# A change to a kernel

A Trainium2 kernel in raw Bass. Each change is traced through the code before it is run; then its result is given, and at the end why.

## The inputs

From the reference program:

~~~python
kernel_name = 'mk_flamingo_gated_d1_seqx_r8_60bf08'
~~~

The reference program's inputs, by name, type and shape:

~~~text
x: float32 [8, 128, 512]
ctx_4096: float32 [8, 128, 512]
g_xattn: float32 [1]
g_ffn: float32 [1]
L0_xattn_Wq: float32 [4096, 512]
L0_xattn_Wk: float32 [1024, 512]
L0_xattn_Wv: float32 [1024, 512]
L0_xattn_Wd: float32 [512, 4096]
L0_ffn_gate_q: int32 [1792, 512]
L0_ffn_gate_absmax: float32 [14336]
L0_ffn_up_q: int32 [1792, 512]
L0_ffn_up_absmax: float32 [14336]
L0_ffn_down_q: int32 [512, 1792]
L0_ffn_down_absmax: float32 [14336]
~~~

## The kernel

This version passes the check below. Parts that the changes do not touch are left out, as marked.

~~~python
from contextlib import ExitStack
import concourse.bass as bass
from concourse import mybir
ALU = mybir.AluOpType
ACT = mybir.ActivationFunctionType
F32 = mybir.dt.float32
F32R = mybir.dt.float32r
I32 = mybir.dt.int32
AX_X = mybir.AxisListType.X
P = 128
B, S, D = 8, 128, 512
TOK = B * S
HALF = TOK // 2
KT = D // P
NG, NE = 8, 4
M = 1792
MT = M // P
# ... lines 18 to 39 stand in the diff
    (12, 13): (0.12190712988376617, -0.16882582008838654),
# ... lines 41 to 44 left out
    (6, 7): (0.09105003625154495, 0.0),
# ... lines 46 to 53 stand in the diff
def flamingo(nc, x, ctx_t, gates, w_groups, ff_q, ff_absmax, out):
    ff_w = nc.dram_tensor("ff_dequantised", (P, FF), F32, kind="Internal").ap()
    with ExitStack() as stack:
        def sb(name, shape, dt=F32, on=None):
            return (on or stack).enter_context(nc.sbuf_tensor(name, shape, dt))
        def sem(name):
            return stack.enter_context(nc.semaphore(name))
        banks = [stack.enter_context(nc.psum_tensor(f"bank{i}", [P, D], F32)) for i in range(8)]
        proj_ps, s_ps, t_ps, o_ps, y_ps = banks[0:2], banks[2:4], banks[4], banks[5], banks[6:8]
        g_ps, u_ps = (banks[2:4], banks[6:8]), (banks[4:6], banks[0:2])
        xs = sb("xs", [P, B, D])
        ln_hi = sb("ln_hi", [P, KT, TOK], F32R)
        ln_lo = sb("ln_lo", [P, KT, TOK], F32R)
        xn = [sb(f"xn{i}", [P, D]) for i in range(2)]
        ident = sb("ident", [P, P])
# ... lines 69 to 77 left out
        attn = ExitStack()
        ctx_hi = sb("ctx_hi", [P, KT, TOK], F32R, attn)
        ctx_lo = sb("ctx_lo", [P, KT, TOK], F32R, attn)
        w_raw = [sb(f"w_raw{i}", [P, PIECE], F32, attn) for i in range(2)]
        w_hi = sb("w_hi", [P, W_G], F32R, attn)
        w_lo = sb("w_lo", [P, W_G], F32R, attn)
        k_hi = sb("k_hi", [P, TOK], F32R, attn)
# ... lines 85 to 92 stand in the diff
        rinv = [sb(f"rinv{i}", [P, NE], F32, attn) for i in range(2)]
# ... lines 94 to 107 stand in the diff
        gu_hi = [sb(f"gu_hi{i}", [P, 2, KT, P], F32R, ffs) for i in range(2)]
        gu_lo = [sb(f"gu_lo{i}", [P, 2, KT, P], F32R, ffs) for i in range(2)]
        silu = [sb(f"silu{i}", [P, HALF], F32, ffs) for i in range(2)]
        dn_raw = [sb(f"dn_raw{i}", [P, D], F32, ffs) for i in range(2)]
        h = sb("h", [P, MT, TOK], F32, ffs)
        dn_hi = [sb(f"dn_hi{i}", [P, D], F32R, ffs) for i in range(2)]
        dn_lo = [sb(f"dn_lo{i}", [P, D], F32R, ffs) for i in range(2)]
# ... lines 115 to 121 stand in the diff
        dn_in = [sem(f"dn_in{i}") for i in range(2)]
        out_done = sem("out_done")
        ident_zero, ident_done, mask_zero, mask_done = sem("ident_zero"), sem("ident_done"), sem("mask_zero"), sem("mask_done")
        half_set, line_at_set, gate_done = sem("half_set"), sem("line_at_set"), sem("gate_done")
        stats_done, mv_done, eps_done, rstd_done = sem("stats_done"), sem("mv_done"), sem("eps_done"), sem("rstd_done")
        xn_done, ln_turned, ln_hi_done, ln_split = sem("xn_done"), sem("ln_turned"), sem("ln_hi_done"), sem("ln_split")
        ctx_hi_done, ctx_split = sem("ctx_hi_done"), sem("ctx_split")
        w_hi_done, w_split = sem("w_hi_done"), sem("w_split")
        proj_done, proj_hi, proj_split = sem("proj_done"), sem("proj_hi"), sem("proj_split")
        s_done, s_masked, max_done, bias_done = sem("s_done"), sem("s_masked"), sem("max_done"), sem("bias_done")
        exp_done, rinv_done, norm_done = sem("exp_done"), sem("rinv_done"), sem("norm_done")
        t_done, pt_hi_done, pt_split = sem("t_done"), sem("pt_hi_done"), sem("pt_split")
        o_done, ot_hi_done, ot_split = sem("o_done"), sem("ot_hi_done"), sem("ot_split")
        y_done, y_added = sem("y_done"), sem("y_added")
        qc_done, act_lines, pool_lines = sem("qc_done"), sem("act_lines"), sem("pool_lines")
        env_step, env_done, w_scaled = sem("env_step"), sem("env_done"), sem("w_scaled")
# ... lines 138 to 140 left out
        down_done, fin_ready, fin_done = sem("down_done"), sem("fin_ready"), sem("fin_done")
        def f32(ap):
            return ap.bitcast(F32)
        def flat(tile):
            return tile[:, :, :].rearrange("p a b -> p (a b)")
        def flat4(tile):
            return tile[:, :, :, :].rearrange("p a k m -> p (a k m)")
# ... lines 148 to 179 stand in the diff
            else:
                dve.wait_ge(x_in[b], 16)
            nc.vector.bn_stats(stats[:, b, :], xs[:, b, :]).then_inc(stats_done, 1)
            dve.wait_ge(stats_done, done + b + 1)
            nc.vector.bn_aggr(mv[:, b, :], stats[:, b, :]).then_inc(mv_done, 1)
            dve.wait_ge(mv_done, done + b + 1)
            nc.vector.tensor_scalar(eps_var[:, b:b + 1], mv[:, b, 1:2], EPS, None, ALU.add).then_inc(eps_done, 1)
        def ln_power(pool, done, b):
            pool.wait_ge(eps_done, done + b + 1)
            nc.gpsimd.tensor_tensor(rstd[:, b:b + 1], eps_var[:, b:b + 1], minus_half[:, b:b + 1], ALU.pow).then_inc(rstd_done, 1)
        def ln_norm(dve, done, b):
            dve.wait_ge(rstd_done, done + b + 1)
            wait_past(dve, ln_turned, done + b - 1)
            nc.vector.tensor_scalar(xn[b % 2][:, :], xs[:, b, :], mv[:, b, 0:1], rstd[:, b:b + 1],
                                    ALU.subtract, ALU.mult).then_inc(xn_done, 1)
        def ln_turn(pe, done, b):
# ... lines 196 to 219 stand in the diff
            def load_absmax(c):
                for i in range(2):
                    sp.dma_start(absmax[64 * i:64 * (i + 1), :],
                                 ff_absmax[i, bass.ds(c * CH, CH)].partition_broadcast(64)).then_inc(absmax_in, 16)
            def store(c):
                sp.wait_ge(w_scaled, c + 1)
                sp.dma_start(ff_w[:, bass.ds(c * CH, CH)], w_out[:, :]).then_inc(w_stored, 16)
# ... lines 227 to 230 left out
            with sp.Fori(0, CHUNKS - 3) as c:
# ... lines 232 to 243 stand in the diff
                sp.dma_start(gu_raw[i][:, :], ff_w[:, bass.ds(j * FF_J, 2 * D)]).then_inc(gu_in[i], 16)
            def load_dn(j, i, free):
# ... lines 246 to 254 stand in the diff
            with sp.Fori(1, MT // 2) as jj:
                for i in range(2):
                    load_dn(jj * 2 + i, i, True)
            for b in range(B):
                sp.wait_ge(fin_done, b + 1)
                sp.dma_start(out[b], xs[:, b, :]).then_inc(out_done, 16)
            sp.wait_ge(out_done, 16 * B)
        @block.gpsimd
# ... lines 263 to 269 stand in the diff
                nc.gpsimd.tensor_tensor(lo, raw, f32(piece(p, w_raw, w_hi)[1]), ALU.subtract).then_inc(w_split, 1)
            def next_w(g, p, last):
# ... lines 272 to 278 stand in the diff
                                        ALU.mult).then_inc(norm_done, 1)
            def scale(c, i, ahead):
                pool.wait_ge(qc_done, c + (1 + ahead))
                pool.wait_ge(absmax_in, (c + 1) * 32)
                wait_past(pool, w_stored, c * 16)
# ... lines 284 to 315 stand in the diff
            pool.wait_ge(ident_zero, 1)
            nc.gpsimd.affine_select(out=ident[:, :], in_=ident[:, :], compare_op=ALU.not_equal, fill=1.0, base=0,
                                    pattern=[[-1, P]], channel_multiplier=1).then_inc(ident_done, 1)
            pool.wait_ge(mask_zero, 1)
# ... lines 320 to 344 stand in the diff
            with pool.Fori(0, MT // 2) as jj:
                for i in range(2):
# ... lines 347 to 375 stand in the diff
                for key in ACT_LINES:
                    fn = ACT.Relu if key == (8, 9) else ACT.Identity
# ... lines 378 to 414 stand in the diff
                for b in range(B):
                    slot(g, b, False)
            def high_gu(j, i, pair):
                act.wait_ge(gu_in[i], (pair + 1) * 16)
# ... lines 419 to 427 stand in the diff
                    wait_past(act, h_done, 2 * j + (t - 1))
                    nc.scalar.activation(silu[t][:, :], g_ps[i][t][:, :], ACT.Silu).then_inc(silu_done, 1)
            def down_parts(jj, i):
# ... lines 431 to 433 left out
                nc.scalar.activation(dn_hi[i][:, :], dn_raw[i][:, :], ACT.Copy).then_inc(dn_hi_done, 1)
# ... lines 435 to 447 left out
            with act.Fori(1, MT // 2) as jj:
                for i in range(2):
# ... lines 450 to 458 stand in the diff
                nc.vector.tensor_tensor(prob[i][:, :, :], s_ps[i][:, :].rearrange("p (e k) -> p e k", e=NE),
                                        mask[:, :].unsqueeze(1).to_broadcast([P, NE, P]), ALU.add).then_inc(s_masked, 1)
# ... lines 461 to 463 left out
                nc.vector.tensor_scalar(bias[i][:, :], bias[i][:, :], -SCALE, None, ALU.mult).then_inc(bias_done, 1)
# ... lines 465 to 476 stand in the diff
                                               ALU.mult, ALU.add).then_inc(y_added, 1)
# ... lines 478 to 489 stand in the diff
                nc.vector.tensor_tensor(low[:, :], low[:, :], line[i][4, 5][:, :], ALU.min).then_inc(env_step, 1)
                dve.wait_ge(env_step, c * 6 + 3)
                nc.vector.tensor_tensor(up[:, :], up[:, :], line[i][12, 13][:, :], ALU.max).then_inc(env_step, 1)
                dve.wait_ge(env_step, c * 6 + 4)
                nc.vector.scalar_tensor_tensor(low[:, :], q_c[i][:, :], LINE[6, 7][0], low[:, :],
# ... lines 495 to 550 stand in the diff
                slot(0, b, False)
# ... lines 552 to 558 stand in the diff
                for i in range(2):
# ... lines 560 to 575 left out
        def _(pe):
            def product(dst, terms):
                for i, (a_hi, a_lo, b_hi, b_lo) in enumerate(terms):
                    nc.tensor.matmul(dst, a_hi, b_lo, start=(i == 0), stop=False)
# ... lines 580 to 608 stand in the diff
                wait_past(pe, pt_split, n)
                for e in range(NE):
                    mm = nc.tensor.transpose(t_ps[:, e * P:(e + 1) * P], prob[i][:, e, :], ident[:, :])
                mm.then_inc(t_done, 1)
# ... lines 613 to 656 stand in the diff
                for b in range(B):
                    slot(g, b, False)
            for b in range(B + Y_LAG):
                slot(NG - 1, b, True)
            def hidden_tile(i, a, t):
                cols = slice(t * HALF, (t + 1) * HALF)
                product((g_ps, u_ps)[a][i][t][:, :], [(gu_hi[i][:, a, k, :], gu_lo[i][:, a, k, :], ln_hi[:, k, cols], ln_lo[:, k, cols])
                                                      for k in range(KT)]).then_inc((g_done, u_done)[a], 1)
# ... lines 665 to 670 left out
# ... lines 671 to 679 stand in the diff
# ... lines 680 to 685 left out
            def down(jj, first, last):
                for i in range(2):
# ... lines 688 to 690 left out
                    for b in range(B):
# ... lines 692 to 694 left out
                        mm = nc.tensor.matmul(banks[b][:, :], h_hi[i][:, toks], dn_hi[i][:, :], start=False, stop=(last and i == 1))
# ... lines 696 to 703 left out
_INS = ['x', 'ctx_4096', 'g_xattn', 'g_ffn', 'L0_xattn_Wq', 'L0_xattn_Wk', 'L0_xattn_Wv', 'L0_xattn_Wd',
        'L0_ffn_gate_q', 'L0_ffn_gate_absmax', 'L0_ffn_up_q', 'L0_ffn_up_absmax', 'L0_ffn_down_q', 'L0_ffn_down_absmax']
def lay_out(x, ctx_4096, g_xattn, g_ffn, L0_xattn_Wq, L0_xattn_Wk, L0_xattn_Wv, L0_xattn_Wd,
# ... lines 707 to 713 stand in the diff
    gu_absmax = [a.reshape(MT, P, KT, 2).transpose(3, 0, 2, 1).reshape(2, MT, D) for a in (L0_ffn_gate_absmax, L0_ffn_up_absmax)]
    down_absmax = L0_ffn_down_absmax.reshape(D, MT, 2).transpose(2, 1, 0)
# ... lines 716 to 734 left out
~~~

## The check

Each version is built for the chip and then run in the instruction-level simulator with its race detector on. The run must end, and the outputs must be finite and agree with the reference within bounds. A version can fail by a data race, a semaphore race, a deadlock, NaN or inf, wrong values, a read of memory that it has not written, or a refusal by the build. The simulator fills memory that was never written with NaN and refuses most reads of bytes that still belong to an earlier tile.

## Change 1, to the kernel above

~~~diff
--- before.py
+++ after.py
@@ -18,22 +18,28 @@
 SCALE = float(P) ** -0.5
 EPS = 1e-5
 MASKED = -3.0e38
-W_Q = KT * NE * P
-W_KV = 2 * KT * P
+W_QH = KT * 2 * P
+W_K = KT * P
 W_D = NE * D
-W_G = W_KV + W_Q + W_D
-PIECE = (W_Q + W_KV) // 2
-PIECES = 4
-PIECE_COLS = ((W_Q + W_KV, W_D // 2), (W_Q + W_KV + W_D // 2, W_D // 2), (0, PIECE), (PIECE, PIECE))
+W_G = 2 * W_QH + 2 * W_K + W_D
+PIECE_COLS = ((W_G - W_D, W_D // 2), (W_G - W_D // 2, W_D // 2), (2 * W_QH, W_K), (2 * W_QH + W_K, W_K), (0, W_QH), (W_QH, W_QH))
+PIECES, PIECES_AHEAD = 6, 4
+PIECE = W_D // 2
+FIRST_PIECES = (4, 5, 2, 3)
+PIECES_AT = {2: (0, 1), 3: (2,), 4: (3,), 5: (4,), 6: (5,)}
 FF_J = 3 * D
 FF = MT * FF_J
 CHUNKS = NG * B
 CH = FF // CHUNKS
+T_LAG, O_LAG, Y_LAG, TURN_LAG = 1, 2, 3, 5
 LN_T = B
-T_LAG, O_LAG, Y_LAG, ADD_LAG, TURN_LAG = 1, 2, 3, 4, 6
-PROJ_AT = {1: (0,), 2: (1,), 3: (2, 3, 4, 5), 7: (6, 7, 8, 9, 10, 11)}
-PROJ, PROJ_OWN, PROJ_AHEAD = 12, 6, 6
-CHUNKS_AT = {1: (0,), 2: (1,), 3: (2, 3), 4: (4,), 7: (5, 6, 7)}
+TILES = (("q", 1, 0), ("k", 1), ("q", 1, 1), ("v", 1), ("q", 2, 0), ("v", 2), ("q", 2, 1), ("v", 3), ("q", 3, 0), ("q", 3, 1),
+         ("k", 0), ("q", 0, 0), ("v", 0), ("q", 0, 1))
+TILES_AT = ((0, 1), (2, 3), (4, 5), (6, 7), (8,), (9, 10), (11, 12), (13,))
+PROJ, PROJ_AHEAD = len(TILES), 4
+PROJ_OWN = PROJ - PROJ_AHEAD
+FIRST_TILES = (11, 13, 10, 12)
+PAIR = 2 * P
 LINE = {
     (8, 9): (0.08134990185499191, -0.001769605907611549),
     (10, 11): (0.0918029248714447, -0.029296472668647766),
@@ -46,8 +52,12 @@
 }
 ACT_LINES = ((8, 9), (14, 15), (0, 1), (10, 11))
 POOL_LINES = ((2, 3), (4, 5), (12, 13))
-def proj_tiles(b, last):
-    return tuple(n for n in PROJ_AT.get(b, ()) if n < PROJ_OWN or not last)
+def tile_no(*tile):
+    return TILES.index(tile)
+def slot_tiles(b, last):
+    return tuple(n for n in (TILES_AT[b] if b < B else ()) if n < PROJ_OWN or not last)
+def second_tile(b, last):
+    return slot_tiles(b - 1, last)[1:] if b else ()
 def wait_past(engine, semaphore, count):
     if not isinstance(count, int) or count > 0:
         engine.wait_ge(semaphore, count)
@@ -85,8 +95,8 @@
         k_lo = sb("k_lo", [P, TOK], F32R, attn)
         v_hi = sb("v_hi", [P, B, P], F32R, attn)
         v_lo = sb("v_lo", [P, B, P], F32R, attn)
-        q_hi = sb("q_hi", [P, NE, HALF], F32R, attn)
-        q_lo = sb("q_lo", [P, NE, HALF], F32R, attn)
+        q_hi = sb("q_hi", [P, 2, NE, PAIR], F32R, attn)
+        q_lo = sb("q_lo", [P, 2, NE, PAIR], F32R, attn)
         prob = [sb(f"prob{i}", [P, NE, P], F32, attn) for i in range(2)]
         bias = [sb(f"bias{i}", [P, NE], F32, attn) for i in range(2)]
         rsum = [sb(f"rsum{i}", [P, NE], F32, attn) for i in range(2)]
@@ -94,14 +104,14 @@
         q_raw = sb("q_raw", [P, CH], I32, attn)
         absmax = sb("absmax", [P, CH], F32, attn)
         q_c = [sb(f"q_c{i}", [P, CH], F32, attn) for i in range(2)]
-        line = [{k: sb(f"line{k[0]}_{i}", [P, CH], F32, attn) for k in LINE if k != (6, 7)} for i in range(2)]
         w_out = sb("w_out", [P, CH], F32, attn)
         with ExitStack() as first:
             ctx_raw = sb("ctx_raw", [P, KT, TOK], F32, first)
-        pt_hi = [sb(f"pt_hi{i}", [P, NE, P], F32R, attn) for i in range(2)]
-        pt_lo = [sb(f"pt_lo{i}", [P, NE, P], F32R, attn) for i in range(2)]
-        ot_hi = [sb(f"ot_hi{i}", [P, NE, P], F32R, attn) for i in range(2)]
-        ot_lo = [sb(f"ot_lo{i}", [P, NE, P], F32R, attn) for i in range(2)]
+        line = [{k: sb(f"line{k[0]}_{i}", [P, CH], F32, attn) for k in LINE if k != (6, 7)} for i in range(2)]
+        pt_hi = sb("pt_hi", [P, NE, P], F32R, attn)
+        pt_lo = sb("pt_lo", [P, NE, P], F32R, attn)
+        ot_hi = sb("ot_hi", [P, NE, P], F32R, attn)
+        ot_lo = sb("ot_lo", [P, NE, P], F32R, attn)
         attn.close()
         ffs = ExitStack()
         gu_raw = [sb(f"gu_raw{i}", [P, 2 * D], F32, ffs) for i in range(2)]
@@ -115,7 +125,7 @@
         h_hi = [sb(f"h_hi{i}", [P, TOK], F32R, ffs) for i in range(2)]
         h_lo = [sb(f"h_lo{i}", [P, TOK], F32R, ffs) for i in range(2)]
         ffs.close()
-        x_in, ctx_in, gates_in = [sem(f"x_in{b}") for b in range(B)], sem("ctx_in"), sem("gates_in")
+        x_in, ctx_in, gates_in = [sem(f"x_in{b}") for b in range(B)], [sem(f"ctx_in{k}") for k in range(KT)], sem("gates_in")
         w_in = [sem(f"w_in{i}") for i in range(2)]
         q_in, absmax_in, w_stored = sem("q_in"), sem("absmax_in"), sem("w_stored")
         gu_in = [sem(f"gu_in{i}") for i in range(2)]
@@ -148,32 +158,40 @@
         def h_cols(j, t=None):
             at, n = (j * TOK, TOK) if t is None else (j * TOK + t * HALF, HALF)
             return h[:, :, :].rearrange("p j t -> p (j t)")[:, bass.ds(at, n)]
+        def wq(w, kt, e):
+            at = e // 2 * W_QH + (kt * 2 + e % 2) * P
+            return w[:, at:at + P]
         def wk(w, kt):
-            return w[:, W_Q + kt * P:W_Q + (kt + 1) * P]
+            return w[:, 2 * W_QH + kt * P:2 * W_QH + (kt + 1) * P]
         def wv(w, kt):
-            return w[:, W_Q + (KT + kt) * P:W_Q + (KT + kt + 1) * P]
-        def wq(w, kt, e):
-            at = kt * NE * P + e * P
-            return w[:, at:at + P]
+            return w[:, 2 * W_QH + W_K + kt * P:2 * W_QH + W_K + (kt + 1) * P]
         def wd(w, e):
-            at = W_KV + W_Q + e * D
+            at = W_G - W_D + e * D
             return w[:, at:at + D]
+        def proj_src(n, bank):
+            return bank[:, 0:PAIR] if TILES[n][0] == "v" else bank[:, :]
         def proj_dst(n, v, k, q):
-            if n < 2:
-                return v[:, n * 4:(n + 1) * 4, :].rearrange("p b d -> p (b d)")
-            if n < 10:
-                return q[:, (n - 2) % 4, :]
-            return k[:, (n - 10) * HALF:(n - 9) * HALF]
+            kind, at = TILES[n][:2]
+            if kind == "v":
+                return v[:, at * 2:(at + 1) * 2, :].rearrange("p b d -> p (b d)")
+            if kind == "k":
+                return k[:, at * HALF:(at + 1) * HALF]
+            heads = TILES[n][2] * 2
+            return q[:, at % 2, heads:heads + 2, :].rearrange("p e t -> p (e t)")
+        def made(g, n):
+            return g * PROJ + (PROJ_AHEAD + n)
         def nproj(g, n):
             return g * PROJ + (PROJ_AHEAD + n + 1)
         def npiece(g, p):
-            return g * PIECES + (p + 3)
+            return g * PIECES + (PIECES_AHEAD + p - 1)
         def piece(p, raw, w):
             at, n = PIECE_COLS[p]
             return raw[p % 2][:, 0:n], w[:, at:at + n]
         def batch_of(g, b, lag):
             n = g * B + (b - lag)
             return None if isinstance(n, int) and not 0 <= n < NG * B else n
+        def ln_bank(done, b):
+            return (proj_ps if done else y_ps)[b % 2]
         def ln_stats(dve, done, b):
             if done:
                 dve.wait_ge(y_added, (NG - 1) * B + b + 1)
@@ -196,24 +214,29 @@
             pe.wait_ge(xn_done, done + b + 1)
             wait_past(pe, ln_split, done + b - 1)
             for k in range(KT):
-                mm = nc.tensor.transpose(banks[b % 2][:, k * P:(k + 1) * P], xn[b % 2][:, k * P:(k + 1) * P], ident[:, :])
+                mm = nc.tensor.transpose(ln_bank(done, b)[:, k * P:(k + 1) * P], xn[b % 2][:, k * P:(k + 1) * P], ident[:, :])
             mm.then_inc(ln_turned, 1)
         def ln_high(act, done, b):
             act.wait_ge(ln_turned, done + b + 1)
-            nc.scalar.activation(ln_hi[:, :, b * P:(b + 1) * P], banks[b % 2][:, :].rearrange("p (k t) -> p k t", k=KT),
+            nc.scalar.activation(ln_hi[:, :, b * P:(b + 1) * P], ln_bank(done, b)[:, :].rearrange("p (k t) -> p k t", k=KT),
                                  ACT.Copy).then_inc(ln_hi_done, 1)
         def ln_low(dve, done, b):
             dve.wait_ge(ln_hi_done, done + b + 1)
             at = slice(b * P, (b + 1) * P)
-            nc.vector.tensor_tensor(ln_lo[:, :, at], banks[b % 2][:, :].rearrange("p (k t) -> p k t", k=KT),
+            nc.vector.tensor_tensor(ln_lo[:, :, at], ln_bank(done, b)[:, :].rearrange("p (k t) -> p k t", k=KT),
                                     f32(ln_hi[:, :, at]), ALU.subtract).then_inc(ln_split, 1)
         block = stack.enter_context(nc.Block())
         @block.sync
         def _(sp):
-            for b in range(B):
+            def load_x(b):
                 sp.dma_start(xs[:, b, :], x[b]).then_inc(x_in[b], 16)
+            for b in range(4):
+                load_x(b)
+            for k in range(KT):
+                sp.dma_start(ctx_raw[:, k, :], ctx_t[k * P:(k + 1) * P, :]).then_inc(ctx_in[k], 16)
+            for b in range(4, B):
+                load_x(b)
             sp.dma_start(gate_raw[:, :], gates.partition_broadcast(P)).then_inc(gates_in, 16)
-            sp.dma_start(ctx_raw[:, :, :], ctx_t.rearrange("(k p) t -> p k t", p=P)).then_inc(ctx_in, 16)
             def load_q(c):
                 wait_past(sp, qc_done, c)
                 sp.dma_start(q_raw[:, :], ff_q[:, bass.ds(c * CH, CH)]).then_inc(q_in, 16)
@@ -232,12 +255,6 @@
                 load_q(c + 3)
                 store(c)
                 load_absmax(c + 1)
-            for c in range(CHUNKS - 3, CHUNKS):
-                store(c)
-                if c + 1 < CHUNKS:
-                    load_absmax(c + 1)
-            sp.wait_ge(w_stored, 16 * CHUNKS)
-            sp.wait_ge(proj_done, nproj(NG - 1, PROJ_OWN - 1))
             def load_gu(j, i, free):
                 if free:
                     sp.wait_ge(gu_split, j - 1)
@@ -246,9 +263,17 @@
                 if free:
                     sp.wait_ge(dn_split, j - 1)
                 sp.dma_start(dn_raw[i][:, :], ff_w[:, bass.ds(j * FF_J + 2 * D, D)]).then_inc(dn_in[i], 16)
+            sp.wait_ge(proj_done, nproj(NG - 1, tile_no("v", 3)))
+            sp.wait_ge(w_stored, 16 * (CHUNKS - 3))
             for i in range(2):
                 load_gu(i, i, False)
+            for c in range(CHUNKS - 3, CHUNKS):
+                store(c)
+                if c + 1 < CHUNKS:
+                    load_absmax(c + 1)
+            for i in range(2):
                 load_dn(i, i, False)
+            sp.wait_ge(w_stored, 16 * CHUNKS)
             with sp.Fori(1, MT // 2) as jj:
                 for i in range(2):
                     load_gu(jj * 2 + i, i, True)
@@ -263,7 +288,8 @@
         def _(pool):
             def load_w(g, p):
                 at, n = PIECE_COLS[p]
-                pool.dma_start(w_raw[p % 2][:, 0:n], w_groups[g + 1 if p >= 2 else g, :, at:at + n]).then_inc(w_in[p % 2], 16)
+                of = g if p < 2 else g + 1
+                pool.dma_start(w_raw[p % 2][:, 0:n], w_groups[of, :, at:at + n]).then_inc(w_in[p % 2], 16)
             def low_w(g, p):
                 raw, lo = piece(p, w_raw, w_lo)
                 pool.wait_ge(w_hi_done, npiece(g, p))
@@ -272,7 +298,7 @@
                 low_w(g, p)
                 if not last:
                     pool.wait_ge(w_split, npiece(g, p))
-                    load_w(g + 1 if p >= 2 else g, (p + 2) % PIECES)
+                    load_w(g + (p + 2) // PIECES, (p + 2) % PIECES)
             def norm(n, i):
                 pool.wait_ge(rinv_done, n + 1)
                 nc.gpsimd.tensor_tensor(prob[i][:, :, :], prob[i][:, :, :], rinv[i][:, :].unsqueeze(2).to_broadcast([P, NE, P]),
@@ -284,32 +310,32 @@
                 pool.wait_ge(env_done, c + 1)
                 nc.gpsimd.tensor_tensor(w_out[:, :], line[i][8, 9][:, :], absmax[:, :], ALU.mult).then_inc(w_scaled, 1)
             def chunk(c, i):
-                if isinstance(c, int) and c == 0:
-                    pool.wait_ge(qc_done, 1)
+                if isinstance(c, int) and c < 2:
+                    pool.wait_ge(qc_done, c + 1)
                 else:
-                    scale(c - 1, 1 - i, 1)
+                    scale(c - 2, i, 2)
                 for key in POOL_LINES:
                     a, o = LINE[key]
                     nc.gpsimd.tensor_scalar(line[i][key][:, :], q_c[i][:, :], a, o, ALU.mult, ALU.add).then_inc(pool_lines, 1)
             def slot(g, b, last):
                 if b < B:
+                    chunk(g * B + b, b % 2)
                     norm(g * B + b, b % 2)
-                for k in CHUNKS_AT.get(b, ()):
-                    if b == 3:
-                        next_w(g, k - 2, last)
-                    chunk(g * B + k, k % 2)
-                if b in (4, 5) and not last:
-                    next_w(g, b - 2, last)
-                if last and 0 <= b - ADD_LAG < B:
-                    ln_power(pool, LN_T, b - ADD_LAG)
+                elif b < B + 2:
+                    scale(g * B + b - 2, b % 2, 0)
+                for p in PIECES_AT.get(b, ()):
+                    if p < 2 or not last:
+                        next_w(g, p, last)
+                if last and 0 <= b - Y_LAG < B:
+                    ln_power(pool, LN_T, b - Y_LAG)
             def low_gu(j, i):
                 pool.wait_ge(gu_hi_done, j + 1)
                 nc.gpsimd.tensor_tensor(flat4(gu_lo[i]), gu_raw[i][:, :], f32(flat4(gu_hi[i])), ALU.subtract).then_inc(gu_split, 1)
             def low_dn(j, i):
                 pool.wait_ge(dn_hi_done, j + 1)
                 nc.gpsimd.tensor_tensor(dn_lo[i][:, :], dn_raw[i][:, :], f32(dn_hi[i][:, :]), ALU.subtract).then_inc(dn_split, 1)
-            load_w(-1, 2)
-            load_w(-1, 3)
+            load_w(-1, FIRST_PIECES[0])
+            load_w(-1, FIRST_PIECES[1])
             nc.gpsimd.memset(ident[:, :], 0.0).then_inc(ident_zero, 1)
             nc.gpsimd.memset(mask[:, :], 0.0).then_inc(mask_zero, 1)
             nc.gpsimd.memset(minus_half[:, :], -0.5).then_inc(half_set, 1)
@@ -320,25 +346,30 @@
             nc.gpsimd.affine_select(out=mask[:, :], in_=mask[:, :], compare_op=ALU.is_ge, fill=MASKED, base=0,
                                     pattern=[[-1, P]], channel_multiplier=1).then_inc(mask_done, 1)
             pool.wait_ge(half_set, 1)
-            for b in range(B):
+            for b in range(2):
                 ln_power(pool, 0, b)
-            for p in range(2):
-                pool.wait_ge(w_split, p + 1)
-                load_w(0, p)
-            for k in range(2):
+            for i in range(2):
+                pool.wait_ge(w_split, i + 1)
+                load_w(-1, FIRST_PIECES[2 + i])
+            for b in range(2, 4):
+                ln_power(pool, 0, b)
+            for k in range(0, KT, 2):
                 pool.wait_ge(ctx_hi_done, k + 1)
                 nc.gpsimd.tensor_tensor(ctx_lo[:, k, :], ctx_raw[:, k, :], f32(ctx_hi[:, k, :]), ALU.subtract).then_inc(ctx_split, 1)
+            for b in range(4, B):
+                ln_power(pool, 0, b)
+            for i in range(2):
+                pool.wait_ge(w_split, i + 3)
+                load_w(0, i)
             for b in range(B):
                 slot(0, b, False)
             with pool.Fori(1, NG - 1) as g:
                 for b in range(B):
                     slot(g, b, False)
-            for b in range(B + ADD_LAG):
-                if b == B:
-                    scale(CHUNKS - 1, (CHUNKS - 1) % 2, 0)
-                if b >= B + 2:
-                    low_gu(b - B - 2, b - B - 2)
+            for b in range(B + Y_LAG):
                 slot(NG - 1, b, True)
+                if b >= B + 1:
+                    low_gu(b - B - 1, b - B - 1)
             with pool.Fori(1, MT // 2) as jj:
                 for i in range(2):
                     low_gu(jj * 2 + i, i)
@@ -347,29 +378,32 @@
                     low_dn(jj * 2 + i, i)
         @block.scalar
         def _(act):
+            def high_part(p):
+                raw, hi = piece(p, w_raw, w_hi)
+                nc.scalar.activation(hi, raw, ACT.Copy).then_inc(w_hi_done, 1)
             def high_w(g, p):
-                raw, hi = piece(p, w_raw, w_hi)
-                act.wait_ge(w_in[p % 2], g * (PIECES // 2 * 16) + (p // 2 + 2) * 16)
+                act.wait_ge(w_in[p % 2], g * (PIECES // 2 * 16) + (p // 2 + PIECES_AHEAD // 2) * 16 )
                 if p < 2:
                     wait_past(act, y_done, g * B)
                 else:
-                    wait_past(act, proj_done, nproj(g, PROJ_OWN - 1) if not isinstance(g, int) or g >= 0 else 0)
-                nc.scalar.activation(hi, raw, ACT.Copy).then_inc(w_hi_done, 1)
-            def proj_high(g, n):
-                act.wait_ge(proj_done, nproj(g, n))
-                nc.scalar.activation(proj_dst(n, v_hi, k_hi, q_hi), proj_ps[n % 2][:, :], ACT.Copy).then_inc(proj_hi, 1)
+                    used = {2: ("k", 1), 3: ("v", 3), 4: ("q", 3, 0), 5: ("q", 3, 1)}[p]
+                    act.wait_ge(proj_done, nproj(g, tile_no(*used)))
+                high_part(p)
+            def proj_high(done, n, i):
+                act.wait_ge(proj_done, done + 1)
+                nc.scalar.activation(proj_dst(n, v_hi, k_hi, q_hi), proj_src(n, proj_ps[i]), ACT.Copy).then_inc(proj_hi, 1)
             def exps(n, i):
                 act.wait_ge(bias_done, n + 1)
                 for e in range(NE):
                     ins = nc.scalar.activation(prob[i][:, e, :], prob[i][:, e, :], ACT.Exp, bias=bias[i][:, e:e + 1],
                                                scale=SCALE, accum_out=rsum[i][:, e:e + 1])
                 ins.then_inc(exp_done, 1)
-            def pt_high(n, i):
+            def pt_high(n):
                 act.wait_ge(t_done, n + 1)
-                nc.scalar.activation(flat(pt_hi[i]), t_ps[:, :], ACT.Copy).then_inc(pt_hi_done, 1)
-            def ot_high(n, i):
+                nc.scalar.activation(flat(pt_hi), t_ps[:, :], ACT.Copy).then_inc(pt_hi_done, 1)
+            def ot_high(n):
                 act.wait_ge(o_done, n + 1)
-                nc.scalar.activation(flat(ot_hi[i]), o_ps[:, :], ACT.Copy).then_inc(ot_hi_done, 1)
+                nc.scalar.activation(flat(ot_hi), o_ps[:, :], ACT.Copy).then_inc(ot_hi_done, 1)
             def chunk(c, i):
                 act.wait_ge(qc_done, c + 1)
                 wait_past(act, w_scaled, c - 1)
@@ -378,37 +412,48 @@
                     nc.scalar.activation(line[i][key][:, :], q_c[i][:, :], fn, bias=line_at[:, key[0]:key[0] + 1],
                                          scale=LINE[key][0]).then_inc(act_lines, 1)
             def slot(g, b, last):
-                if (n := batch_of(g, b, O_LAG)) is not None:
-                    ot_high(n, b % 2)
-                if (n := batch_of(g, b, T_LAG)) is not None:
-                    pt_high(n, (b - 1) % 2)
+                for n in second_tile(b, last):
+                    proj_high(made(g, n), n, n % 2)
                 if b < B:
                     exps(g * B + b, b % 2)
-                tiles = proj_tiles(b, last)
-                chunks = CHUNKS_AT.get(b, ())
-                for k in range(max(len(tiles), len(chunks))):
-                    if b == 3 and k < 2:
-                        high_w(g, k)
-                    if k < len(tiles):
-                        proj_high(g, tiles[k])
-                    if k < len(chunks):
-                        chunk(g * B + chunks[k], chunks[k] % 2)
-                if b in (4, 5) and not last:
-                    high_w(g, b - 2)
+                if (n := batch_of(g, b, O_LAG)) is not None:
+                    ot_high(n)
+                if (n := batch_of(g, b, T_LAG)) is not None:
+                    pt_high(n)
+                if b < B:
+                    chunk(g * B + b, b % 2)
+                for n in slot_tiles(b, last)[:1]:
+                    proj_high(made(g, n), n, n % 2)
+                for p in PIECES_AT.get(b, ()):
+                    if p < 2 or not last:
+                        high_w(g, p)
                 if last and 0 <= b - TURN_LAG < B:
                     ln_high(act, LN_T, b - TURN_LAG)
+            def first_piece(i):
+                act.wait_ge(w_in[i % 2], (i // 2 + 1) * 16)
+                high_part(FIRST_PIECES[i])
             act.wait_ge(line_at_set, len(ACT_LINES))
-            for b in range(B):
+            first_piece(0)
+            for b in range(2):
                 ln_high(act, 0, b)
-                if b in (2, 5):
-                    high_w(-1, 2 + b // 3)
-            act.wait_ge(ctx_in, 16)
+            first_piece(1)
+            for b in range(2, 4):
+                ln_high(act, 0, b)
+            first_piece(2)
             for k in range(KT):
+                act.wait_ge(ctx_in[k], 16)
                 nc.scalar.activation(ctx_hi[:, k, :], ctx_raw[:, k, :], ACT.Copy).then_inc(ctx_hi_done, 1)
+                if k < 2:
+                    proj_high(k, FIRST_TILES[k], k)
+            first_piece(3)
+            for b in range(4, 6):
+                ln_high(act, 0, b)
+            for i in range(2):
+                proj_high(2 + i, FIRST_TILES[2 + i], i)
+            for b in range(6, B):
+                ln_high(act, 0, b)
             act.wait_ge(gates_in, 16)
             nc.scalar.activation(gate[:, :], gate_raw[:, :], ACT.Tanh).then_inc(gate_done, 1)
-            for n in range(PROJ_AHEAD):
-                proj_high(-1, PROJ_OWN + n)
             for b in range(B):
                 slot(0, b, False)
             with act.Fori(1, NG - 1) as g:
@@ -419,9 +464,9 @@
                 wait_past(act, u_done, 2 * (j - 1))
                 nc.scalar.activation(flat4(gu_hi[i]), gu_raw[i][:, :], ACT.Copy).then_inc(gu_hi_done, 1)
             for b in range(B + TURN_LAG):
-                if B + 1 <= b < B + 3:
-                    high_gu(b - B - 1, b - B - 1, 0)
                 slot(NG - 1, b, True)
+                if B <= b < B + 2:
+                    high_gu(b - B, b - B, 0)
             def silus(j, i):
                 for t in range(2):
                     act.wait_ge(g_done, 2 * j + (t + 1))
@@ -450,9 +495,9 @@
                     down_parts(jj, i)
         @block.vector
         def _(dve):
-            def proj_low(g, n):
-                dve.wait_ge(proj_hi, nproj(g, n))
-                nc.vector.tensor_tensor(proj_dst(n, v_lo, k_lo, q_lo), proj_ps[n % 2][:, :],
+            def proj_low(done, n, i):
+                dve.wait_ge(proj_hi, done + 1)
+                nc.vector.tensor_tensor(proj_dst(n, v_lo, k_lo, q_lo), proj_src(n, proj_ps[i]),
                                         f32(proj_dst(n, v_hi, k_hi, q_hi)), ALU.subtract).then_inc(proj_split, 1)
             def softmax(n, i):
                 dve.wait_ge(s_done, n + 1)
@@ -465,12 +510,12 @@
             def rinvs(n, i):
                 dve.wait_ge(exp_done, n + 1)
                 nc.vector.reciprocal(rinv[i][:, :], rsum[i][:, :]).then_inc(rinv_done, 1)
-            def pt_low(n, i):
+            def pt_low(n):
                 dve.wait_ge(pt_hi_done, n + 1)
-                nc.vector.tensor_tensor(flat(pt_lo[i]), t_ps[:, :], f32(flat(pt_hi[i])), ALU.subtract).then_inc(pt_split, 1)
-            def ot_low(n, i):
+                nc.vector.tensor_tensor(flat(pt_lo), t_ps[:, :], f32(flat(pt_hi)), ALU.subtract).then_inc(pt_split, 1)
+            def ot_low(n):
                 dve.wait_ge(ot_hi_done, n + 1)
-                nc.vector.tensor_tensor(flat(ot_lo[i]), o_ps[:, :], f32(flat(ot_hi[i])), ALU.subtract).then_inc(ot_split, 1)
+                nc.vector.tensor_tensor(flat(ot_lo), o_ps[:, :], f32(flat(ot_hi)), ALU.subtract).then_inc(ot_split, 1)
             def add_y(n, b):
                 dve.wait_ge(y_done, n + 1)
                 nc.vector.scalar_tensor_tensor(xs[:, b, :], y_ps[b % 2][:, :], gate[:, 0:1], xs[:, b, :],
@@ -478,12 +523,14 @@
             def codes(c, i):
                 dve.wait_ge(q_in, (c + 1) * 16)
                 nc.vector.tensor_scalar(q_c[i][:, :], q_raw[:, :], -7.0, None, ALU.add).then_inc(qc_done, 1)
-            def envelope(c, i):
+            def envelope(c, i, steps):
                 up, low = line[i][8, 9], line[i][0, 1]
-                dve.wait_ge(act_lines, (c + 1) * 4)
-                nc.vector.tensor_tensor(up[:, :], up[:, :], line[i][14, 15][:, :], ALU.max).then_inc(env_step, 1)
-                dve.wait_ge(pool_lines, (c + 1) * 3)
-                nc.vector.tensor_tensor(low[:, :], low[:, :], line[i][2, 3][:, :], ALU.min).then_inc(env_step, 1)
+                if steps == "first":
+                    dve.wait_ge(act_lines, (c + 1) * 4)
+                    nc.vector.tensor_tensor(up[:, :], up[:, :], line[i][14, 15][:, :], ALU.max).then_inc(env_step, 1)
+                    dve.wait_ge(pool_lines, (c + 1) * 3)
+                    nc.vector.tensor_tensor(low[:, :], low[:, :], line[i][2, 3][:, :], ALU.min).then_inc(env_step, 1)
+                    return
                 dve.wait_ge(env_step, c * 6 + 1)
                 nc.vector.tensor_tensor(up[:, :], up[:, :], line[i][10, 11][:, :], ALU.max).then_inc(env_step, 1)
                 dve.wait_ge(env_step, c * 6 + 2)
@@ -495,56 +542,66 @@
                                                ALU.mult, ALU.min).then_inc(env_step, 1)
                 dve.wait_ge(env_step, c * 6 + 6)
                 nc.vector.scalar_tensor_tensor(up[:, :], low[:, :], 0.0, up[:, :], ALU.min, ALU.add).then_inc(env_done, 1)
-            def chunk(c, i):
-                envelope(c, i)
-                if not isinstance(c, int) or c + 2 < CHUNKS:
-                    codes(c + 2, i)
             def slot(g, b, last):
                 if b < B:
                     softmax(g * B + b, b % 2)
-                if (n := batch_of(g, b, O_LAG)) is not None:
-                    ot_low(n, b % 2)
-                if (n := batch_of(g, b, T_LAG)) is not None:
-                    pt_low(n, (b - 1) % 2)
-                if (n := batch_of(g, b, ADD_LAG)) is not None:
-                    add_y(n, (b - ADD_LAG) % B)
+                for n in second_tile(b, last):
+                    proj_low(made(g, n), n, n % 2)
+                env = batch_of(g, b, 1) if b <= B else None
+                if env is not None:
+                    envelope(env, (b - 1) % 2, "first")
+                if (n := batch_of(g, b, Y_LAG)) is not None:
+                    add_y(n, (b - Y_LAG) % B)
                 if b < B:
                     rinvs(g * B + b, b % 2)
-                if last and 0 <= b - ADD_LAG < B:
-                    ln_stats(dve, LN_T, b - ADD_LAG)
-                if last and 0 <= b - ADD_LAG - 1 < B:
-                    ln_norm(dve, LN_T, b - ADD_LAG - 1)
-                if last and 0 <= b - TURN_LAG - 1 < B:
-                    ln_low(dve, LN_T, b - TURN_LAG - 1)
-                tiles = proj_tiles(b, last)
-                chunks = CHUNKS_AT.get(b, ())
-                for k in range(max(len(tiles), len(chunks))):
-                    if k < len(tiles):
-                        proj_low(g, tiles[k])
-                    if k < len(chunks):
-                        chunk(g * B + chunks[k], chunks[k] % 2)
-            def low_first_w(p):
-                raw, lo = piece(p, w_raw, w_lo)
-                dve.wait_ge(w_hi_done, p - 1)
-                nc.vector.tensor_tensor(lo, raw, f32(piece(p, w_raw, w_hi)[1]), ALU.subtract).then_inc(w_split, 1)
+                if (n := batch_of(g, b, O_LAG)) is not None:
+                    ot_low(n)
+                if (n := batch_of(g, b, T_LAG)) is not None:
+                    pt_low(n)
+                if last and 0 <= b - Y_LAG < B:
+                    ln_stats(dve, LN_T, b - Y_LAG)
+                if last and 0 <= b - Y_LAG - 1 < B:
+                    ln_norm(dve, LN_T, b - Y_LAG - 1)
+                if env is not None:
+                    envelope(env, (b - 1) % 2, "rest")
+                if b < (B - 1 if last else B):
+                    codes(g * B + b + 1, (b + 1) % 2)
+                for n in slot_tiles(b, last)[:1]:
+                    proj_low(made(g, n), n, n % 2)
+                if last and 0 <= b - TURN_LAG < B:
+                    ln_low(dve, LN_T, b - TURN_LAG)
+            def first_piece(i):
+                raw, lo = piece(FIRST_PIECES[i], w_raw, w_lo)
+                dve.wait_ge(w_hi_done, i + 1)
+                nc.vector.tensor_tensor(lo, raw, f32(piece(FIRST_PIECES[i], w_raw, w_hi)[1]), ALU.subtract).then_inc(w_split, 1)
             for key in ACT_LINES:
                 nc.vector.memset(line_at[:, key[0]:key[0] + 1], LINE[key][1]).then_inc(line_at_set, 1)
-            for b in range(B + 3):
+            def first_ln(b):
                 if b < B:
                     ln_stats(dve, 0, b)
                 if 1 <= b <= B:
                     ln_norm(dve, 0, b - 1)
-                if b >= 3:
-                    ln_low(dve, 0, b - 3)
-                if b in (6, 9):
-                    low_first_w(2 + b // 9)
-            for c in range(2):
-                codes(c, c)
-            for k in range(2, KT):
+                if b >= 2:
+                    ln_low(dve, 0, b - 2)
+            for b in range(3):
+                first_ln(b)
+            first_piece(0)
+            first_ln(3)
+            first_piece(1)
+            first_ln(4)
+            first_piece(2)
+            for k in range(1, KT, 2):
                 dve.wait_ge(ctx_hi_done, k + 1)
                 nc.vector.tensor_tensor(ctx_lo[:, k, :], ctx_raw[:, k, :], f32(ctx_hi[:, k, :]), ALU.subtract).then_inc(ctx_split, 1)
-            for n in range(PROJ_AHEAD):
-                proj_low(-1, PROJ_OWN + n)
+                proj_low(k // 2, FIRST_TILES[k // 2], k // 2)
+            first_piece(3)
+            for b in range(5, 8):
+                first_ln(b)
+            for i in range(2):
+                proj_low(2 + i, FIRST_TILES[2 + i], i)
+            for b in range(8, B + 2):
+                first_ln(b)
+            codes(0, 0)
             dve.wait_ge(gate_done, 1)
             dve.wait_ge(mask_done, 1)
             for b in range(B):
@@ -552,7 +609,7 @@
             with dve.Fori(1, NG - 1) as g:
                 for b in range(B):
                     slot(g, b, False)
-            for b in range(B + TURN_LAG + 1):
+            for b in range(B + TURN_LAG):
                 slot(NG - 1, b, True)
             dve.wait_ge(w_stored, 16 * CHUNKS)
             with dve.Fori(0, MT // 2) as jj:
@@ -580,29 +637,32 @@
                     nc.tensor.matmul(dst, a_lo, b_hi, start=False, stop=False)
                     mm = nc.tensor.matmul(dst, a_hi, b_hi, start=False, stop=(i == len(terms) - 1))
                 return mm
-            def project(g, n):
-                pe.wait_ge(proj_split, nproj(g, n) - 2) if not (isinstance(g, int) and nproj(g, n) <= 2) else None
-                dst = proj_ps[n % 2]
-                if n < 2:
-                    for t in range(4):
-                        toks = slice((n * 4 + t) * P, (n * 4 + t + 1) * P)
+            def project(done, n, i):
+                wait_past(pe, proj_split, done - 1)
+                kind, at = TILES[n][:2]
+                dst = proj_ps[i]
+                if kind == "v":
+                    for t in range(2):
+                        toks = slice((at * 2 + t) * P, (at * 2 + t + 1) * P)
                         mm = product(dst[:, t * P:(t + 1) * P],
                                      [(ctx_hi[:, k, toks], ctx_lo[:, k, toks], wv(w_hi, k), wv(w_lo, k)) for k in range(KT)])
-                elif n < 10:
-                    cols = slice(HALF, TOK) if n < PROJ_OWN else slice(0, HALF)
-                    e = (n - 2) % 4
-                    mm = product(dst[:, :], [(wq(w_hi, k, e), wq(w_lo, k, e), ln_hi[:, k, cols], ln_lo[:, k, cols]) for k in range(KT)])
+                elif kind == "q":
+                    cols = slice(at * PAIR, (at + 1) * PAIR)
+                    for t in range(2):
+                        e = TILES[n][2] * 2 + t
+                        mm = product(dst[:, t * PAIR:(t + 1) * PAIR],
+                                     [(wq(w_hi, k, e), wq(w_lo, k, e), ln_hi[:, k, cols], ln_lo[:, k, cols]) for k in range(KT)])
                 else:
-                    cols = slice((n - 10) * HALF, (n - 9) * HALF)
+                    cols = slice(at * HALF, (at + 1) * HALF)
                     mm = product(dst[:, :], [(wk(w_hi, k), wk(w_lo, k), ctx_hi[:, k, cols], ctx_lo[:, k, cols]) for k in range(KT)])
                 mm.then_inc(proj_done, 1)
             def scores(n, b):
                 wait_past(pe, s_masked, n - 1)
-                at = slice(b % 4 * P, (b % 4 + 1) * P)
+                at = slice(b % 2 * P, (b % 2 + 1) * P)
                 keys = slice(b * P, (b + 1) * P)
                 for e in range(NE):
                     mm = product(s_ps[b % 2][:, e * P:(e + 1) * P],
-                                 [(q_hi[:, e, at], q_lo[:, e, at], k_hi[:, keys], k_lo[:, keys])])
+                                 [(q_hi[:, b // 2 % 2, e, at], q_lo[:, b // 2 % 2, e, at], k_hi[:, keys], k_lo[:, keys])])
                 mm.then_inc(s_done, 1)
             def turn(n, i):
                 pe.wait_ge(norm_done, n + 1)
@@ -613,44 +673,50 @@
             def attend(n, b):
                 pe.wait_ge(pt_split, n + 1)
                 wait_past(pe, ot_split, n)
-                product(o_ps[:, :], [(v_hi[:, b, :], v_lo[:, b, :], flat(pt_hi[b % 2]), flat(pt_lo[b % 2]))]).then_inc(o_done, 1)
+                product(o_ps[:, :], [(v_hi[:, b, :], v_lo[:, b, :], flat(pt_hi), flat(pt_lo))]).then_inc(o_done, 1)
             def out_project(n, b):
                 pe.wait_ge(ot_split, n + 1)
                 wait_past(pe, y_added, n - 1)
-                product(y_ps[b % 2][:, :], [(ot_hi[b % 2][:, e, :], ot_lo[b % 2][:, e, :], wd(w_hi, e), wd(w_lo, e))
+                product(y_ps[b % 2][:, :], [(ot_hi[:, e, :], ot_lo[:, e, :], wd(w_hi, e), wd(w_lo, e))
                                             for e in range(NE)]).then_inc(y_done, 1)
+            q_for = {0: -1, 2: tile_no("q", 1, 1), 4: tile_no("q", 2, 1), 6: tile_no("q", 3, 1)}
+            v_for = {0: tile_no("v", 0) - PROJ, 2: tile_no("v", 1), 4: tile_no("v", 2), 6: tile_no("v", 3)}
+            pieces_for = {tile_no("k", 0): 2, tile_no("q", 0, 0): 4, tile_no("q", 0, 1): 5}
             def slot(g, b, last):
                 if b < B:
-                    if b == 0:
-                        pe.wait_ge(proj_split, nproj(g, -1))
-                    if b == 4:
-                        pe.wait_ge(proj_split, nproj(g, PROJ_OWN - 1))
+                    if b in q_for:
+                        pe.wait_ge(proj_split, nproj(g, q_for[b]))
                     scores(g * B + b, b)
-                if (n := batch_of(g, b, O_LAG)) is not None:
-                    if b - O_LAG in (0, 4):
-                        pe.wait_ge(proj_split, nproj(g, (b - O_LAG) // 4))
-                    attend(n, (b - O_LAG) % B)
-                if (n := batch_of(g, b, T_LAG)) is not None:
-                    turn(n, (b - T_LAG) % 2)
-                for t in proj_tiles(b, last):
-                    if t == PROJ_OWN:
-                        pe.wait_ge(w_split, npiece(g, 3))
-                    project(g, t)
-                if last and 0 <= b - TURN_LAG < 5:
-                    ln_turn(pe, LN_T, b - TURN_LAG)
                 if (n := batch_of(g, b, Y_LAG)) is not None:
                     if b == Y_LAG:
                         pe.wait_ge(w_split, npiece(g, 1))
                     out_project(n, (b - Y_LAG) % B)
+                if (n := batch_of(g, b, O_LAG)) is not None:
+                    if b >= O_LAG and b - O_LAG in v_for:
+                        pe.wait_ge(proj_split, nproj(g, v_for[b - O_LAG]))
+                    attend(n, (b - O_LAG) % B)
+                if (n := batch_of(g, b, T_LAG)) is not None:
+                    turn(n, (b - T_LAG) % 2)
+                for t in slot_tiles(b, last):
+                    if t in pieces_for:
+                        pe.wait_ge(w_split, npiece(g, pieces_for[t]))
+                    project(made(g, t), t, t % 2)
+                if last and 0 <= b - TURN_LAG < 6:
+                    ln_turn(pe, LN_T, b - TURN_LAG)
             pe.wait_ge(ident_done, 1)
-            for b in range(B):
+            for b in range(2):
+                ln_turn(pe, 0, b)
+            pe.wait_ge(ln_split, 2)
+            for i in range(PROJ_AHEAD):
+                if i == 2:
+                    for b in range(2, 4):
+                        ln_turn(pe, 0, b)
+                    pe.wait_ge(ctx_split, KT)
+                pe.wait_ge(w_split, i + 1)
+                project(i, FIRST_TILES[i], i % 2)
+            for b in range(4, B):
                 ln_turn(pe, 0, b)
             pe.wait_ge(ln_split, B)
-            pe.wait_ge(w_split, 2)
-            for n in range(PROJ_AHEAD):
-                if n == NE:
-                    pe.wait_ge(ctx_split, KT)
-                project(-1, PROJ_OWN + n)
             for b in range(B):
                 slot(0, b, False)
             with pe.Fori(1, NG - 1) as g:
@@ -671,9 +737,8 @@
             pe.wait_ge(gu_split, 1)
             pe.wait_ge(ln_split, LN_T + B // 2)
             hidden_tile(0, 0, 0)
-            ln_turn(pe, LN_T, 5)
+            ln_turn(pe, LN_T, 6)
             hidden_tile(0, 1, 0)
-            ln_turn(pe, LN_T, 6)
             ln_turn(pe, LN_T, 7)
             pe.wait_ge(ln_split, LN_T + B)
             hidden_tile(0, 0, 1)
@@ -707,7 +772,7 @@
             L0_ffn_gate_q, L0_ffn_gate_absmax, L0_ffn_up_q, L0_ffn_up_absmax, L0_ffn_down_q, L0_ffn_down_absmax):
     import numpy as np
     kv = [w.reshape(NG, P, KT, P).transpose(0, 3, 2, 1).reshape(NG, P, KT * P) for w in (L0_xattn_Wk, L0_xattn_Wv)]
-    wq = L0_xattn_Wq.reshape(NG, NE * P, KT, P).transpose(0, 3, 2, 1).reshape(NG, P, KT * NE * P)
+    wq = L0_xattn_Wq.reshape(NG, 2, 2 * P, KT, P).transpose(0, 4, 1, 3, 2).reshape(NG, P, KT * NE * P)
     wd = L0_xattn_Wd.reshape(D, NG, NE, P).transpose(1, 3, 2, 0).reshape(NG, P, NE * D)
     gu = [q.reshape(MT, P, KT, P).transpose(3, 0, 2, 1).reshape(P, MT, D) for q in (L0_ffn_gate_q, L0_ffn_up_q)]
     down = L0_ffn_down_q.reshape(D, MT, P).transpose(2, 1, 0)
~~~

### Trace

1. The hunks, in order.
- Constants: W_QH=4·2·128=1024, W_K=512, W_D=2048, W_G=2048+1024+2048=5120. Six weight pieces, PIECE=1024. TILES has 14 entries and PROJ_AHEAD=4, so PROJ_OWN=10. T, O, Y and TURN lags are 1, 2, 3, 5.
- Helpers: tile_no, slot_tiles, second_tile, made, nproj, npiece, proj_src, proj_dst, ln_bank.
- SBUF: q_hi/q_lo become [P,2,NE,PAIR]; `line` moves below the `first` scope, so it overlays ctx_raw; pt and ot become single.
- Semaphores: ctx_in becomes four.
- sync: load order and tail. gpsimd: load_w, chunk, slot, prologue. scalar, vector, tensor: slots and prologues. lay_out: wq order.

2. Weight columns. `wq` gives e//2·1024+(kt·2+e%2)·128. lay_out reshapes Wq to (NG,2,256,KT,P) and transposes (0,4,1,3,2), giving (NG,P,half,kt,256). Head e lies in half e//2, at offset (e%2)·128, so it matches. Pieces 0,1 are wd halves at 3072 and 4096; 2 is wk at 2048, 3 is wv at 2560; 4,5 are the q halves. The final concatenation is left out; the old order q, k, v, d agrees with W_Q first. Widths 1024/1024/512/512/1024/1024 fit w_raw.

3. Projection numbering. FIRST_TILES=(11,13,10,12) do q(0,0), q(0,1), k0, v0, with done 0..3. made(0,0)=4. Group g's tile n is 14g+4+n; tile 10 of group 0 is 14, and group 1's tile 0 is 18, which follows tile 13 at 17. Bank is n%2: in-slot tiles 0..13 alternate, and the next tile 0 follows 13. The prologue uses i%2: 0,1,0,1, then tile 0 on bank 0. `wait_past(pe, proj_split, done - 1)` means the tile two back has been split, which frees the bank. It closes.
The last group omits tiles ≥10; TILES_AT[5] is (9,10), so 9 only.

4. Does the order of TILES_AT agree across engines? PE in slot b runs both tiles. ACT runs the first in slot b and the second in slot b+1; DVE likewise. second_tile(b,last) uses b-1, and at b=0 returns (), with slot 7 having one tile, (13,). Order 0,1,2… is kept on every engine. In slot b+1 ACT's second tile waits proj_done, which PE produced in slot b. In the last group slot_tiles(5)=(9,) has no second, and 6 and 7 are empty.

5. Could PE block inside slot b on a split that needs its own later work? PE slot b: scores, out_project, attend(b-2), turn(b-1), tiles. turn(n-1) needs norm_done of slot b-1 (done in Pool slot b-1). attend(b-2) needs pt_split(b-2)+1, whose DVE pt_low comes in DVE slot b-1, after turn in PE slot b-1. out_project(b-3) needs ot_split, from DVE slot b-1 with o_done from PE slot b-1. Tile 0 of slot b needs the split of two tiles back, produced in slot b-1; the second tile needs the split of slot b-1's last, which, where that slot has two, DVE does near the start of slot b after softmax(b). ACT slot b does proj_high of it before exps. No cycle.
q for b=2: nproj(g,2), tile 2 is q(1,1), done in slot 1 first; its split comes at the end of DVE slot 1. b=4: tile 6, slot 3 first. b=6: tile 9, slot 5 first. For b=0: nproj(g,-1)=14g+4 covers the previous tile 13, slot 7 first. All are produced before.
v: attend(2) in slot 4 needs tile 3, whose split is in DVE slot 2. attend(4) in slot 6 needs tile 5, slot 3. attend(6) in slot g+1, b=0: `b >= O_LAG` is false, so no wait for tile 7 there. b-O_LAG=6 gives b=8, only in the last group.

6. Is attend(6), in next-group slot 0, ordered after v(3), tile 7? Tile 7 splits as the second of slot 3, so in DVE slot 4. PE slot 0 waits proj_split nproj(g,-1), past tile 13. Covered.
k: k1 is tile 1, whose split is in DVE slot 1 by second_tile(1). scores(4) waits tile 6: covered. k0 is tile 10, covered at b=0.

7. WAR on q, k, v. q slot at%2: q(2,·), tiles 4 and 6 of slots 2 and 3, overwrite half 0, last read by scores(1) in PE slot 1. ACT writes it after proj_done of tile 4, issued by PE after scores(1); PE matmuls complete in order, as the Trainium skill's TensorE page states. DVE q_lo follows proj_hi. q(3,·), tiles 8, 9 of slots 4, 5, overwrite half 1 read by scores(2), (3): earlier. q(0,·) tiles 11, 13 of slots 6, 7 overwrite half 0 read by scores(5): earlier. q(1,0) tile 0 of slot 0 overwrites half 1 read by scores(7): earlier.
k(0) tile 10 of slot 5 overwrites batches 0–3: scores(3) is earlier. k(1) tile 1 of next slot 0 overwrites 4–7, scores(7): earlier. v(0) tile 12 of slot 6 overwrites batches 0,1: attend(1) in slot 3. v(1) tile 3 of slot 1: batches 2,3, read in slots 4,5 before. v(2) tile 5, slot 2: attend(5) of the previous group, PE slot 7. v(3) tile 7, slot 3: attend(7) in slot 1. All earlier on PE.

8. Weight overwrite. Which tile last uses each piece in a group? Group g+1 weights for q,k,v are loaded into w during group g after the own tiles. Piece 2 (wk) waits tile k1 (slot 0); piece 3 waits tile v3 (slot 3); piece 4 (heads 0,1) waits q(3,0); piece 5 waits q(3,1), tile 9. Tiles 10..13 use the new ones. PE waits: tile 10 on piece 2, tile 11 on 4, tile 13 on 5; tile 12 (v0) has no wait but needs piece 3, which precedes 4 in w_split. Piece order is monotone: npiece(g,p)=6g+3+p, so piece 0 gives 3 as "≥" for Pool's wait on w_hi_done?

9. Check that: first pieces are 4 increments; piece p of group 0 is increment 5+p. npiece(0,0)=0·6+4+0-1=3. That is two short of 5+p if inclusive. In the old code PIECES_AHEAD equivalent was 2 and npiece was p+3 = 2+p+1, inclusive. With 4 ahead the inclusive value is p+5, while the new is p+3.
Pool `pool.wait_ge(w_hi_done, npiece(g, p))` for piece 0 waits 3, and w_hi_done is already 4 after the first pieces. So low_w(0,0) may read w_hi piece 0 before ACT's high_part(0) writes it. Does anything else order them?

10. Search for another order at the first trip, Pool slot(0,2). Pool does chunk(2), norm(2), then next_w(0,0). norm(2) waits rinv_done 3, which follows exps(2) in ACT slot 2. In ACT slot 2 the high_w(0,0) call comes after exps, ot_high, pt_high, chunk and proj_high, so nothing Pool has waited on follows it. low_w(0,0) reads raw w_raw[0] and `f32(piece(p, w_raw, w_hi)[1])`, w_hi columns 3072–4095. Only high_part writes those columns, and group 0 has not yet done so. The DMA load_w(0,0) that filled w_raw[0] was waited for only by ACT, at w_in[0] ≥ (0+2)·16=32; the first pieces on w_raw[0] are i=0,2, counts 16, 32, so piece 0's load is the third and completes at 48.

11. Check of that w_in count, since step 10 finds 32 where 48 looks needed. high_w: g·48+(p//2+PIECES_AHEAD//2)·16 = (0+2)·16 = 32 for p=0. FIRST_PIECES 4,2 go to w_raw[0] (4%2=0, 2%2=0) and 5,3 to w_raw[1]. So two loads per buffer precede, totalling 32, and piece 0 needs 48. The passing code had (p//2+2)·16 with one load ahead per buffer: 16 ahead, 32 for p=0, inclusive. The new count therefore lacks one load: ACT may read w_raw[0] before piece 0's DMA has landed. At ACT's first such read, the count of 32 was already met by first_piece(2). This is a second shortfall of the same kind, one trip per buffer.

12. Consequences of the short counts. Pool's `pool.wait_ge(w_split, npiece(g, p))` before load_w(g,2) waits 3, already true, so w_raw[0] may be overwritten while ACT still reads piece 0. PE's `pe.wait_ge(w_split, npiece(g, 1))` in slot 3 waits 4, met by the prologue, so out_project may read wd before it is split. Each is unordered.

13. Remaining places.
- Single pt: attend(b-2) precedes turn(b-1) on PE, so t_done orders ACT's overwrite. Single ot: out_project(b-3) precedes attend(b-2), so o_done orders it.
- `line` over ctx_raw: ACT's chunk(0) follows proj_done 3, which follows PE's `pe.wait_ge(ctx_split, KT)`. Closed.
- q_c: codes(c+1) follows envelope(c-1), which waited act_lines and pool_lines of c-1; envelope "rest" also reads it earlier on DVE, and its wait on env_step before the last step covers that read. Closed.
- Prologue: Pool's two loads of FIRST_PIECES[2+i] wait w_split i+1, right for the buffer; load_w(0,i) waits i+3. Closed.
- ln_bank: the prologue uses y_ps, the tail proj_ps, clear of the projections by then on PE.

14. Weighing. The earliest fault is at slot 2 of group 0: Pool's low_w(0,0), and ACT's high_w(0,0), read w_raw[0] without a wait that covers piece 0's DMA, and Pool reads w_hi columns unordered with ACT's write. This holds on every schedule as missing order. The w_hi columns are also unwritten if Pool goes first, so a read of memory that it has not written is a second way to fail, but the detector meets the unordered pair on w_raw[0] at the same access. The forecast is a data race.

Verdict before the run: it fails with a data race (chance of passing: 3 in 100).

### Result

The version deadlocked.

~~~text
DeadlockException: Deadlock detected!
simulate(): machine quiescent with 17 timeline(s) still parked — deadlock:
  core 0 I-1437: parked on SemWait { wait: SyncWait { sync_type: semaphore, id: 133, ant_name: Some("rstd_done"), wait_mode: sem_ge_imm, wait_value: Some(3), wait_reg: None }, receive_overhead_ns: 11 }
  core 0 I-216: parked on SemWait { wait: SyncWait { sync_type: semaphore, id: 141, ant_name: Some("w_split"), wait_mode: sem_ge_imm, wait_value: Some(2), wait_reg: None }, receive_overhead_ns: 8 }
  core 0 I-2721: parked on SemWait { wait: SyncWait { sync_type: semaphore, id: 137, ant_name: Some("ln_split"), wait_mode: sem_ge_imm, wait_value: Some(2), wait_reg: None }, receive_overhead_ns: 12 }
  core 0 I-697: parked on SemWait { wait: SyncWait { sync_type: semaphore, id: 135, ant_name: Some("ln_turned"), wait_mode: sem_ge_imm, wait_value: Some(3), wait_reg: None }, receive_overhead_ns: 8 }
  core 0 I-69: parked on SemWait { wait: SyncWait { sync_type: semaphore, id: 160, ant_name: Some("qc_done"), wait_mode: sem_ge_imm, wait_value: Some(1), wait_reg: None }, receive_overhead_ns: 0 }
[cut]
~~~

## Trying a fix

Five waits print before the cut. Vector holds at `rstd_done` 3, from `ln_norm` of batch 2 inside `first_ln(3)`. That needs Pool's third `ln_power`, which the change placed after `pool.wait_ge(w_split, i + 1)`; Pool holds there at 2, and Vector gives the second split only in `first_piece(1)`, after `first_ln(3)`. PE's `ln_split` 2, ACT's `ln_turned` 3 and sync's `qc_done` 1 follow. Powers 2 and 3 must precede those waits; their statistics need no piece. Hidden behind it, steps 9 and 11 hold: piece p is split 6g+5+p, not 6g+3+p, and `w_in` lacks 16. Also, `ln_turn` 0 of the tail, slot 5, reuses tile 8's bank, while `project` of tile 9 waits only for tile 7's split; it needs tile 8's.

~~~diff
--- before.py
+++ after.py
@@ -184,5 +184,5 @@
             return g * PROJ + (PROJ_AHEAD + n + 1)
         def npiece(g, p):
-            return g * PIECES + (PIECES_AHEAD + p - 1)
+            return g * PIECES + (PIECES_AHEAD + p + 1)
         def piece(p, raw, w):
             at, n = PIECE_COLS[p]
@@ -349,9 +349,9 @@
             for b in range(2):
                 ln_power(pool, 0, b)
+            for b in range(2, 4):
+                ln_power(pool, 0, b)
             for i in range(2):
                 pool.wait_ge(w_split, i + 1)
                 load_w(-1, FIRST_PIECES[2 + i])
-            for b in range(2, 4):
-                ln_power(pool, 0, b)
             for k in range(0, KT, 2):
                 pool.wait_ge(ctx_hi_done, k + 1)
@@ -383,5 +383,5 @@
                 nc.scalar.activation(hi, raw, ACT.Copy).then_inc(w_hi_done, 1)
             def high_w(g, p):
-                act.wait_ge(w_in[p % 2], g * (PIECES // 2 * 16) + (p // 2 + PIECES_AHEAD // 2) * 16 )
+                act.wait_ge(w_in[p % 2], g * (PIECES // 2 * 16) + (p // 2 + PIECES_AHEAD // 2 + 1) * 16)
                 if p < 2:
                     wait_past(act, y_done, g * B)
@@ -703,4 +703,5 @@
                     project(made(g, t), t, t % 2)
                 if last and 0 <= b - TURN_LAG < 6:
+                    pe.wait_ge(proj_split, nproj(g, tile_no("q", 3, 0)))
                     ln_turn(pe, LN_T, b - TURN_LAG)
             pe.wait_ge(ident_done, 1)
~~~

Power 2 needs statistics from `first_ln(2)`, and power 3 those at the head of `first_ln(3)`, so Vector reaches `first_piece(1)` and the prologue drains. The larger counts could deadlock, but pieces 0 and 1 are split in Pool slot 2, before PE's slot 3 needs them, and later pieces also come a slot early. The bank wait is met at the end of Vector slot 4. The remaining risk is a hidden race in overlaid memory or in left-out lines. Chance of passing: 85 in 100.

The patched version passed the check.

The run confirms that all four hunks together pass; it tested none alone, and the patched version was not run on a chip. The patch cures the cycle but over-orders: "Powers 2 and 3 must precede those waits" is false. Only power 2 must, and only before the second wait; `ln_norm` of batch 3 follows `first_piece(1)`. The third piece's load, which had to wait only for the first split, now also waits for batch 3's statistics.

## Why change 1 failed

The deciding rule is in the code: each engine's program stops at an unmet wait, so the call that raises a semaphore must not stand behind a wait that needs a call standing behind the waiter's own wait for that raise. The kernel before the change ran all eight `ln_power` calls before Pool's first `w_split` wait. A chip would hang too; the Trainium skill's page on debugging hangs names an unsatisfiable set of semaphore waits as a cause.

The trace in hindsight. Step 13 went wrong. It closed "Pool's two loads of FIRST_PIECES[2+i] wait w_split i+1, right for the buffer" by checking only the buffer, not whether the increment could arrive. Step 5 looked for cycles only in the slots.

Step 13 also erred on `ln_bank`, "clear of the projections by then on PE". In the last group's slot 5 nothing made the transpose into `proj_ps[0]` wait for tile 8's split: `ln_norm` stands before that `proj_low` in Vector's slot 4.

Steps 9 and 11 hold on the counts. Those faults lie after the hang and were not reached, so step 14's "earliest fault" was false, and with it the forecast of a data race. The patched version corrects the counts and adds the bank wait, so its pass does not show what any of these faults would have done alone.

To carry over. When a prologue is reordered so that two engines alternate work, list each engine's calls in order and, for each wait, find the call that makes the last needed increment and what that call's engine waits on before it; follow those waits in the same way, and see that none leads back to the first. Do this before checking counts in later slots.
